# A change to a kernel

A Trainium2 kernel in raw Bass. Each change is traced through the code before it is run; then its result is given, and at the end why.

## The inputs

From the reference program:

~~~python
kernel_name = 'mk_vit_tower_cls_d2_tok_img1024_r4_653138'
~~~

The reference program's inputs, by name, type and shape:

~~~text
x: float32 [32, 3, 96, 96]
cls_tok: float32 [1, 1, 256]
L0_tok_cls_token: float32 [1, 1, 256]
L0_tok_cls_pos_embedding: float32 [1, 1, 256]
L0_tok_ln1_g: float32 [768]
L0_tok_ln1_b: float32 [768]
L0_tok_W: float32 [768, 256]
L0_tok_bias: float32 [256]
L0_tok_ln2_g: float32 [256]
L0_tok_ln2_b: float32 [256]
L0_attn_w_qkv: float32 [384, 256]
L0_attn_w_proj: float32 [256, 256]
L0_attn_q_gain: float32 [16]
L0_ffn_gate_w: float32 [8, 256]
L0_ffn_shared_gate: float32 [512, 256]
L0_ffn_shared_up: float32 [512, 256]
L0_ffn_shared_down: float32 [256, 512]
L0_ffn_r_gate: float32 [8, 512, 256]
L0_ffn_r_up: float32 [8, 512, 256]
L0_ffn_r_down: float32 [8, 256, 512]
L1_attn_wq: float32 [256, 256]
L1_attn_bq: float32 [256]
L1_attn_wk: float32 [256, 256]
L1_attn_bk: float32 [256]
L1_attn_wv: float32 [256, 256]
L1_attn_bv: float32 [256]
L1_attn_wo: float32 [256, 256]
L1_attn_bo: float32 [256]
L1_ffn_qweights: int32 [6, 256, 256]
L1_ffn_scales: float32 [6, 256, 16]
L1_ffn_biases: float32 [6, 256]
L1_ffn_lora_a: float32 [6, 32, 256]
L1_ffn_lora_b: float32 [6, 256, 32]
L1_ffn_ln_gamma: float32 [3, 256]
L1_ffn_ln_beta: float32 [3, 256]
~~~

## The kernel

This version passes the check below. Parts that the changes do not touch are left out, as marked.

~~~python
from contextlib import ExitStack
import numpy as np
import concourse.bass as bass
from concourse import mybir
ALU = mybir.AluOpType
ACT = mybir.ActivationFunctionType
AX = mybir.AxisListType
F32 = mybir.dt.float32
BF16 = mybir.dt.bfloat16
I32 = mybir.dt.int32
U32 = mybir.dt.uint32
P = 128
IMAGES = 32
GRID = 6
PATCHES = GRID * GRID
SEQ = PATCHES + 2
D = 256
KD = D // P
PATCH_DIM = 3 * 16 * 16
KP = PATCH_DIM // P
TOKENS = SEQ * IMAGES
NT = (TOKENS + P - 1) // P
PATCH_TILES = PATCHES * IMAGES // P
PADDED = NT * P
POS_TILE = P // IMAGES
HEADS, KV_HEADS, HD = 16, 4, 16
# ... lines 27 to 32 left out
EXPERTS = 8
EXPERT_COLS = 2 * KD * F + KF * D
SLOT_TILES = (PADDED - EXPERTS) // P + EXPERTS
FFN_BLOCKS = 3
LORA = 32
ROUND = 1.5 * 2.0 ** 23
LN_EPS = 1e-5
F32_EPS = float(np.finfo(np.float32).eps)
def constants():
# ... lines 42 to 56 left out
    ident = np.eye(P)
    upper = (np.arange(P)[:, None] < np.arange(P)[None]).astype(np.float32)
    ones = np.ones((P, P))
    half = np.arange(P) // KEYPAD
    den = np.concatenate([np.repeat((half == i)[:, None], HD, 1) for i in range(2)], 1)
    left8 = np.tile(EXPERTS - np.arange(EXPERTS), (P, 1))
    below = np.tile((np.arange(EXPERTS)[None, :] < np.arange(EXPERTS)[:, None]).reshape(1, -1), (P, 1))
# ... lines 64 to 70 stand in the diff
        cols.append(a)
        where[name] = (at, a.shape[1])
        at += a.shape[1]
    c["tables"] = np.concatenate(cols, 1)
    s = seq[::IMAGES][:SEQ]
# ... lines 76 to 83 left out
class Signal:
    CREDIT = 2
    def __init__(self, nc, ctx, name, after=None, count=0):
        self.sem = after.sem if after else ctx.enter_context(nc.semaphore(name))
        self.start = after.start + count if after else self.CREDIT
    def done(self, tile):
        return tile + 1 + self.start
    def free(self, tile, depth=2):
        return tile + 1 + self.start - depth
class Transfers:
    def __init__(self, nc, ctx, name):
        self.sem = ctx.enter_context(nc.semaphore(name))
    def done(self, n):
        return 16 * n + 32
class Load:
    def __init__(self, nc, ctx, name, transfers):
        self.sem, self.all = ctx.enter_context(nc.semaphore("loaded_" + name)), 16 * transfers
class Steps:
    def __init__(self, nc, ctx, name):
        self.sem = ctx.enter_context(nc.semaphore(name))
        self.base, self.k, self.total, self.looping = 0, 0, 0, False
    def loop(self, first, steps):
        self.total += self.k
        self.first, self.steps, self.k, self.looping = first, steps, 0, True
    def turn(self, j):
        if self.looping:
            self.base, self.k = self.total + (j - self.first) * self.steps, 0
    def close(self, turns):
        assert self.k == self.steps, (self.k, self.steps)
        self.total += turns * self.steps
        self.base, self.k, self.looping = self.total, 0, False
    def one(self):
        self.k += 1
        return 1
    def sofar(self):
        return self.base + self.k
def tower(nc, ins, out):
    ctx = ExitStack()
    with ctx:
        def sb(name, shape, dt=F32):
            return ctx.enter_context(nc.sbuf_tensor(name, shape, dt))
# ... lines 125 to 134 stand in the diff
            transfers.append(s)
            return s
        def signal(name, after=None, count=0):
            s = Signal(nc, ctx, name, after, count)
            if after is None:
                signals.append(s)
            return s
        def view(region, at, *shape):
            n = int(np.prod(shape))
            letters = "abcd"[:len(shape)]
            ap = region[:, at:at + n]
            if len(shape) == 1:
                return ap
            return ap.rearrange(f"p ({' '.join(letters)}) -> p {' '.join(letters)}", **dict(zip(letters, shape)))
        psum = ctx.enter_context(nc.psum_tensor("psum", [P, 8, 512], F32))
        tab = sb("tab", [P, TABLES["tables"].shape[1]])
        def table(name):
            a, n = WHERE[name]
            return tab[:, a:a + n]
        rot = table("rot").rearrange("p (t c d) -> p t c d", t=NT, c=2)
        ident, upper, ones = table("ident"), table("upper"), table("ones")
        den_ones, left8 = table("den"), table("left8")
# ... lines 157 to 162 stand in the diff
        ownb = sb("ownb", [P, 8 * IMAGES], BF16)
        identb = sb("identb", [P, P], BF16)
        h = sb("h", [P, NT, D])
        hst = sb("hst", [P, NT, 2])
        rstd = sb("rstd", [P, NT])
        var_eps = sb("var_eps", [P, NT])
        minus_half = sb("minus_half", [P, 32])
        bn6 = sb("bn6", [P, 2, 2, 6])
        hst6 = sb("hst6", [P, NT, 6])
        gate = sb("gate", [P, 1])
        zeros = sb("zeros", [P, D])
        front = sb("front", [P, PATCH_TILES * PATCH_DIM + PATCH_TILES * D + KP * D])
# ... lines 175 to 183 left out
        ring = sb("ring", [P, 5632])
# ... lines 185 to 188 left out
        moved = view(front, 0, NT, D)
# ... lines 190 to 340 left out
        rstd_ready = [signal(f"rstd_ready{i}") for i in range(5)]
        def rows_ready(dve, step, n):
            dve.wait_ge(step.sem, step.sofar())
            nc.vector.memset(gate[:, :], 0.0)
            for t in range(NT):
                nc.vector.bn_aggr(hst[:, t, :], hst6[:, t, :]).then_inc(step.sem, step.one())
            dve.wait_ge(step.sem, step.sofar())
            nc.vector.tensor_scalar(var_eps[:, :], hst[:, :, 1], LN_EPS, None, ALU.add).then_inc(hst_ready[n].sem, 1)
        def rows_rstd(pool, n):
            pool.wait_ge(hst_ready[n].sem, hst_ready[n].done(0))
            nc.gpsimd.tensor_tensor(rstd[:, :], var_eps[:, :], minus_half[:, 0:NT], ALU.pow).then_inc(rstd_ready[n].sem, 1)
# ... lines 352 to 411 left out
            def turn(j, us):
                n = len(us)
                pool.wait_ge(tok_stats.sem, tok_stats.done(j))
                nc.gpsimd.tensor_tensor(tok_rstd[:, 0:n], tok_var[:, 0:n], minus_half[:, 0:n], ALU.pow).then_inc(tok_rstd_ready.sem, 1)
                pool.wait_ge(tok_stats2.sem, tok_stats2.done(j))
                nc.gpsimd.tensor_tensor(tok_rstd2[:, 0:n], tok_var2[:, 0:n], minus_half[:, 0:n], ALU.pow).then_inc(tok_rstd2_ready.sem, 1)
# ... lines 418 to 443 left out
            def turn(j, us):
                for u in us:
                    t = 2 * j + u
                    act.wait_ge(tok_turned.sem, tok_turned.done(t))
                    act.wait_ge(tok_projected.sem, tok_projected.free(t))
                    nc.scalar.copy(tok_xT[u][:, 0:4, :], psum[:, 2 * u, :])
                    nc.scalar.copy(tok_xT[u][:, 4:KP, :], psum[:, 2 * u + 1, 0:2 * P]).then_inc(tok_xT_ready.sem, 1)
# ... lines 451 to 532 left out
    minus_half[:, 0:1].rearrange("p (a o) -> p a o", o=1).to_broadcast((P, 2, HK)), ALU.pow).then_inc(qkv_rs_ready.sem, 1)
# ... lines 534 to 765 left out
        MOE_CHUNKS = [(a, min(2 * P, TOKENS - a)) for a in range(0, TOKENS, 2 * P)]
        MOE_EARLY = 3
        SHARED_EARLY = 2 * MOE_EARLY
        GROUPS = 2 * len(MOE_CHUNKS) + SLOT_TILES
# ... lines 770 to 794 left out
        moe_normed, moe_turned, moe_xT_ready = Count("moe_normed"), Count("moe_turned"), Count("moe_xT_ready")
        moe_logits, moe_top_ready, moe_tanh = Count("moe_logits"), Count("moe_top_ready"), Count("moe_tanh")
        moe_score_ready, moe_scaled = Count("moe_score_ready"), Count("moe_scaled")
        upto_ready, ranked, slots_ready = Count("upto_ready"), Count("ranked"), Count("slots_ready")
        experts_of_ready = Count("experts_of_ready")
        gate_done, up_done, silu_done, hidden_done = Count("gate_done"), Count("up_done"), Count("silu_done"), Count("hidden_done")
        sh_down, sh_added = Count("sh_down"), Count("sh_added")
        sl_turned, sl_xT_ready = Count("sl_turned"), Count("sl_xT_ready")
        sl_hidden_turned, sl_hT_ready = Count("sl_hidden_turned"), Count("sl_hT_ready")
        sl_down, sl_y_ready = Count("sl_down"), Count("sl_y_ready")
        rows_moved = sem("rows_moved")
        rows_back = [sem(f"rows_back{c}") for c in range(NT // 2)]
# ... lines 807 to 822 left out
        def moe_vector(dve, step):
# ... lines 824 to 904 left out
            for g in range(GROUPS + 1):
# ... lines 906 to 909 left out
                if g >= 1 and slot_step(g - 1) is not None:
                    t = slot_step(g - 1)
                    dve.wait_ge(sl_down.sem, sl_down.done(t))
                    if t >= 2:
                        dve.wait_ge(slot_out[t % 2], 16 * (t // 2))
                    nc.vector.tensor_copy(sl_y[t % 2], psum[:, 2, 0:D]).then_inc(sl_y_ready.sem, 1)
                if g >= 1 and shared_step(g - 1) is not None and shared_step(g - 1)[1] == 1:
# ... lines 917 to 930 stand in the diff
            pool.wait_ge(zeroed.sem, zeroed.all)
            for t in range(NT):
                pool.wait_ge(moe_scaled.sem, moe_scaled.done(t))
                nc.gpsimd.indirect_dma_start(xs_dram, bass.IndirectOffsetOnAxis(ap=slot_of[:, t:t + 1], axis=0),
                                             moved[:, t, :], None).then_inc(rows_moved, 16)
            pool.wait_ge(rows_moved, 16 * NT)
            pool.wait_ge(slot_out[0], 16 * ((SLOT_TILES + 1) // 2))
# ... lines 938 to 954 left out
            sp.dma_start(l1_bias[:, :], ins["l1_bias"]).then_inc(l_l1.sem, 16)
# ... lines 956 to 960 left out
            sp.dma_start(ffn_q, ins["ffn_q"]).then_inc(l_ffn.sem, 16)
            sp.dma_start(ffn_s, ins["ffn_s"]).then_inc(l_ffn.sem, 16)
# ... lines 963 to 1126 left out
        l1_wT = front[:, 8192:9216].bitcast(BF16).rearrange("p (k d) -> p k d", k=KD)
        l1_bias = sb("l1_bias", [P, 6])
# ... lines 1129 to 1133 left out
        ffn_q = view(experts, 0, 3072).bitcast(I32)
        ffn_s = view(experts, 3072, 3072)
        ffn_w = view(experts, 3072, 2 * FFN_BLOCKS, KD, D)
        l1_x = view(experts, 6144, NT, D)
        l1_f = view(experts, 8704, 6, PADDED)
        l1_s = view(experts, 16384, NT, HEADS * IMAGES)
        l1_xT = experts[:, 21504:22784].bitcast(BF16).rearrange("p (k n) -> p k n", k=KD)
        l1_o = view(front, 3840, NT, D)
        small = sb("small", [P, 48])
        w_amax = sb("w_amax", [P, 8])
        w_s = sb("w_s", [P, 8])
        w_inv = sb("w_inv", [P, 8])
        b_s = sb("b_s", [P, 6])
        b_inv = sb("b_inv", [P, 6])
        b_off = sb("b_off", [P, 6])
        peak_in = sb("peak_in", [P, 3])
        peak_row = sb("peak_row", [P, 1])
        peak_diag = sb("peak_diag", [P, 3])
        peaks = sb("peaks", [P, 3])
        tile_peak = sb("tile_peak", [P, NT])
# ... lines 1154 to 1157 left out
        l1_w_ready = signal("l1_w_ready")
        peak_cand = signal("peak_cand")
# ... lines 1160 to 1166 stand in the diff
            nc.vector.tensor_reduce(peak_row[0:n, :], psum[0:n, 7, 0:P], AX.X, ALU.max).then_inc(step.sem, step.one())
            dve.wait_ge(step.sem, step.sofar())
            nc.vector.tensor_scalar(peak_diag[0:n, 0:n], ident[0:n, 0:n], peak_row[0:n, 0:1], None, ALU.mult).then_inc(peak_diag_ready.sem, 1)
            dve.wait_ge(peak_spread.sem, peak_spread.done(i))
            nc.vector.tensor_copy(peaks[:, 0:n], psum[:, 7, 0:n]).then_inc(step.sem, step.one())
            dve.wait_ge(step.sem, step.sofar())
        def peak_tensor(pe, which, n):
            i = BINS[which]
            pe.wait_ge(peak_cand.sem, peak_cand.done(i))
            nc.tensor.transpose(psum[0:n, 7, 0:P], peak_in[:, 0:n], ident).then_inc(peak_turned.sem, 1)
            pe.wait_ge(peak_diag_ready.sem, peak_diag_ready.done(i))
            nc.tensor.matmul(psum[:, 7, 0:n], ones[0:n, :], peak_diag[0:n, 0:n], start=True, stop=True).then_inc(peak_spread.sem, 1)
# ... lines 1179 to 1205 left out
        def l1_weights_tensor(pe, t):
# ... lines 1207 to 1210 left out
            if i == 0:
                pe.wait_ge(sh_added.sem, sh_added.done(MOE_EARLY - 1))
            else:
                pe.wait_ge(l1_w_ready.sem, l1_w_ready.done(i - 1))
            bank = psum[:, 3, :].bitcast(BF16)
            for k in range(KD):
# ... lines 1217 to 1357 stand in the diff
        sm_v = [sm(1, u) for u in range(2)]
        sm_r = [sm(2, u) for u in range(2)]
# ... lines 1360 to 1372 left out
        sm_whole = signal("sm_whole")
        sm_power = signal("sm_power")
# ... lines 1375 to 1381 stand in the diff
        def by_head(ap):
            return ap.rearrange("p (g n) -> p g n", g=HEADS)
# ... lines 1384 to 1390 stand in the diff
            nc.vector.memset(pow_b[:, :], 127.0 * 2.0 ** 23).then_inc(step.sem, step.one())
            nc.vector.reciprocal(small[:, 24:25], peaks[:, 0:1]).then_inc(step.sem, step.one())
            nc.vector.tensor_tensor(small[:, 25:26], small[:, 9:10], small[:, 10:11], ALU.mult).then_inc(step.sem, step.one())
            dve.wait_ge(step.sem, step.sofar())
            nc.vector.tensor_scalar(kq, small[:, 24:25], 127.0, None, ALU.mult).then_inc(step.sem, step.one())
            nc.vector.scalar_tensor_tensor(aw_s, peaks[:, 0:1], HD ** -0.5 / 127.0, small[:, 25:26], ALU.mult, ALU.mult).then_inc(step.sem, step.one())
# ... lines 1397 to 1483 left out
        def l1_softmax_scalar(act):
            act.wait_ge(sm_scale_ready.sem, sm_scale_ready.done(0))
            with act.Fori(0, NT // 2) as j:
# ... lines 1487 to 1496 left out
                for u in range(2):
                    act.wait_ge(sm_poly.sem, sm_poly.done(2 * j + u))
                    nc.scalar.activation(sm_z[u], sm_z[u], ACT.Relu, bias=cq_i).then_inc(sm_relu.sem, 1)
        pv_f = [view(ring, u * N1, N1) for u in range(2)]
        pv_b = [view(ring, 1024 + u * N1 // 2, N1 // 2).bitcast(BF16) for u in range(2)]
        pv_t = [view(ring, 1536 + u * N1 // 2, N1 // 2).bitcast(BF16) for u in range(2)]
        pv_v = [view(ring, 2048 + u * P, P).bitcast(BF16).rearrange("p (c n) -> p c n", c=KD) for u in range(2)]
# ... lines 1504 to 1514 stand in the diff
            nc.vector.reciprocal(small[:, 44:45], peaks[:, 0:1]).then_inc(step.sem, step.one())
            nc.vector.scalar_tensor_tensor(ps_vs, peaks[:, 0:1], 1.0 / (128.0 * 127.0), small[:, 11:12], ALU.mult, ALU.mult).then_inc(step.sem, step.one())
            dve.wait_ge(step.sem, step.sofar())
            nc.vector.tensor_scalar(k_inv, small[:, 44:45], 127.0, None, ALU.mult).then_inc(pv_scale_ready.sem, 1)
            step.loop(0, 2)
            with dve.Fori(0, NT // 2) as j:
                step.turn(j)
# ... lines 1522 to 1559 left out
            peak_tensor(pe, "probs", 1)
# ... lines 1561 to 1649 left out
        def l1_out_tensor(pe):
# ... lines 1651 to 1654 left out
            with pe.Fori(0, NT // 2) as j:
                for u in range(2):
# ... lines 1657 to 1659 left out
                    for k in range(KD):
                        tr = nc.tensor.transpose(psum[:, 4 + u, :].bitcast(BF16)[:, k * P:(k + 1) * P], o_b[u][:, k * P:(k + 1) * P], identb[:, :])
# ... lines 1662 to 1669 left out
        B = FFN_BLOCKS
# ... lines 1671 to 1674 left out
        ffn_xT = view(experts, 16384, KD, PADDED)
# ... lines 1676 to 1680 left out
        ffn_mean = sb("ffn_mean", [P, B])
# ... lines 1682 to 1696 stand in the diff
            a, n = FFN_CHUNKS[c]
# ... lines 1698 to 1704 stand in the diff
                    if n >= 2:
                        pe.wait_ge(lora_stored.sem, lora_stored.done(n - 2))
                    nc.tensor.matmul(psum[:, 5 + n % 2, 0:D], lora_a[0:LORA, i, k * P:(k + 1) * P], lora_b[0:LORA, i, :], start=True, stop=False)
                    nc.tensor.matmul(psum[:, 5 + n % 2, 0:D], ident, ffn_w[:, i, k, :], start=False, stop=True).then_inc(lora_added.sem, 1)
            pe.wait_ge(l_ffn_cols.sem, l_ffn_cols.all)
            pe.wait_ge(lora_stored.sem, lora_stored.done(2 * B * KD - 1))
            for c in range(KD):
                tr = nc.tensor.transpose(psum[:, 5, c * 4 * B:(c + 1) * 4 * B], ffn_in[:, c * P:(c + 1) * P], ident[0:4 * B, 0:4 * B])
            tr.then_inc(ffn_cols_turned.sem, 1)
            pe.wait_ge(ffn_cols_ready.sem, ffn_cols_ready.done(0))
            nc.tensor.matmul(psum[:, 6, 0:4 * B * KD], ones, ffn_cols[:, :, :], start=True, stop=True).then_inc(ffn_cols_summed.sem, 1)
        def lora_scalar(act):
            for i in range(2 * B):
                for k in range(KD):
                    n = KD * i + k
                    act.wait_ge(lora_added.sem, lora_added.done(n))
                    total = lora_sum[:, i // 2, k:k + 1] if i % 2 == 0 else None
# ... lines 1722 to 1724 left out
            act.wait_ge(lora_stored.sem, lora_stored.done(2 * B * KD - 1))
            nc.scalar.mul(lora_mean[:, :, :], lora_sum[:, :, :], -1.0 / D).then_inc(lora_meaned.sem, 1)
            act.wait_ge(lora_meaned.sem, lora_meaned.done(0))
            for b in range(B):
                for k in range(KD):
                    nc.scalar.activation(ffn_w[:, 2 * b, k, :], ffn_w[:, 2 * b, k, :], ACT.Identity, bias=lora_mean[:, b, k:k + 1]).then_inc(ffn_w_ready.sem, 1)
# ... lines 1731 to 1739 stand in the diff
            nc.vector.tensor_reduce(ffn_mean[:, :], sums, AX.X, ALU.add).then_inc(step.sem, step.one())
            dve.wait_ge(step.sem, step.sofar())
            nc.vector.scalar_tensor_tensor(ffn_first_b[:, :, :], ffn_mean[:, :].rearrange("p (b o) -> p b o", o=1).to_broadcast((P, B, KD)),
                                           -1.0 / D, ffn_cols[:, 0:2 * B:2, :], ALU.mult, ALU.add).then_inc(ffn_bias_ready.sem, 1)
        def ffn_vector(dve, step):
            dve.wait_ge(rstd_ready[3].sem, rstd_ready[3].done(0))
# ... lines 1746 to 1820 left out
            def summed(n):
                pe.wait_ge(ffn_squared.sem, ffn_squared.done(n))
                if n >= 2:
                    pe.wait_ge(ffn_var_ready.sem, ffn_var_ready.done(n - 2))
                for u in range(2):
                    for k in range(KD):
                        mm = nc.tensor.matmul(psum[:, 2 + n % 2, u:u + 1], ffn_sq[n % 2][:, k, u * P:(u + 1) * P], ones[:, 0:1],
                                              start=(k == 0), stop=(k == KD - 1))
                mm.then_inc(ffn_summed.sem, 1)
# ... lines 1830 to 1931 left out
        def _(pool):
            setup_pool(pool)
            tok_pool(pool)
            qkv_pool(pool)
# ... lines 1936 to 1942 stand in the diff
        @block.scalar
        def _(act):
            tok_scalar(act)
            qkv_scalar(act)
# ... lines 1947 to 1955 stand in the diff
            ffn_scalar(act)
        @block.tensor
        def _(pe):
            setup_tensor(pe)
            tok_tensor(pe)
            qkv_tensor(pe)
# ... lines 1962 to 1970 stand in the diff
        @block.vector
        def _(dve):
            step = Steps(nc, ctx, "vector_steps")
            setup_vector(dve, step)
            tok_vector(dve, step)
            qkv_vector(dve, step)
# ... lines 1977 to 1982 stand in the diff
            l1_softmax_vector(dve, step)
# ... lines 1984 to 2033 left out
~~~

## The check

Each version is built for the chip and then run in the instruction-level simulator with its race detector on. The run must end, and the outputs must be finite and agree with the reference within bounds. A version can fail by a data race, a semaphore race, a deadlock, NaN or inf, wrong values, a read of memory that it has not written, or a refusal by the build. The simulator fills memory that was never written with NaN and refuses most reads of bytes that still belong to an earlier tile.

## Change 1, to the kernel above

~~~diff
--- before.py
+++ after.py
@@ -64,7 +64,8 @@
     slots = np.tile(np.arange(SLOT_TILES), (P, 1))
     parts = [("rot", rot), ("ident", ident), ("upper", upper), ("ones", ones), ("den", den), ("left8", left8),
              ("below", below), ("slots", slots),
-             ("kv_own", np.arange(P)[:, None] // 32 == np.arange(KV_HEADS)[None])]
+             ("kv_own", np.arange(P)[:, None] // 32 == np.arange(KV_HEADS)[None]),
+             ("odd_even", np.arange(P)[:, None] // HD % 2 == np.arange(2)[None])]
     at, cols, where = 0, [], {}
     for name, a in parts:
         a = a.astype(np.float32)
@@ -125,10 +126,11 @@
         def sem(name):
             return ctx.enter_context(nc.semaphore(name))
         class Count:
-            def __init__(self, name):
-                self.sem = ctx.enter_context(nc.semaphore(name))
+            def __init__(self, name, after=None, total=0):
+                self.sem = after.sem if after else ctx.enter_context(nc.semaphore(name))
+                self.start = after.start + total if after else 0
             def done(self, n):
-                return n + 1
+                return self.start + n + 1
         signals, transfers = [], []
         def transfer(name):
             s = Transfers(nc, ctx, name)
@@ -157,6 +159,7 @@
         below = table("below").rearrange("p (e f) -> p e f", e=EXPERTS)
         slot_ids = table("slots")
         kv_own = table("kv_own")
+        odd_even = table("odd_even")
         maskf = sb("maskf", [P, 4 * SEQ])
         maskb = sb("maskb", [P, 4 * SEQ], BF16)
         ownf = sb("ownf", [P, 8 * IMAGES])
@@ -917,14 +920,6 @@
                     shared_added(shared_step(g - 1)[0])
                 if g < GROUPS and slot_step(g) is not None:
                     l1_weights_vector(dve, step, slot_step(g))
-            for c in range(NT // 2):
-                dve.wait_ge(rows_back[c], 32)
-                dve.wait_ge(sh_added.sem, sh_added.done(c))
-                nc.vector.tensor_tensor(h[:, 2 * c:2 * c + 2, :], h[:, 2 * c:2 * c + 2, :], moved[:, 2 * c:2 * c + 2, :], ALU.add).then_inc(step.sem, step.one())
-                dve.wait_ge(step.sem, step.sofar())
-                for u in range(2):
-                    nc.vector.bn_stats(hst6[:, 2 * c + u, :], h[:, 2 * c + u, :]).then_inc(step.sem, step.one())
-            rows_ready(dve, step, 2)
         def moe_pool(pool):
             rows_rstd(pool, 1)
             pool.wait_ge(slots_ready.sem, slots_ready.done(0))
@@ -1160,7 +1155,7 @@
         peak_turned = signal("peak_turned")
         peak_diag_ready = signal("peak_diag_ready")
         peak_spread = signal("peak_spread")
-        BINS = {"x": 0, "qkv": 1, "scores": 2, "probs": 3, "out": 4}
+        BINS = {"x": 0, "qk": 1, "scores": 2, "probs": 3, "out": 4}
         def peak(dve, step, which, n):
             i = BINS[which]
             dve.wait_ge(peak_turned.sem, peak_turned.done(i))
@@ -1217,141 +1212,185 @@
                 for c in range(2):
                     tr = nc.tensor.transpose(bank[:, k * D + c * P:k * D + c * P + P], l1_wi[i][:, c, k * P:(k + 1) * P], identb[:, :])
             tr.then_inc(l1_w_turned.sem, 1)
-        l1_xb = [view(ring, u * P, P).bitcast(BF16) for u in range(2)]
-        l1_x_ready = signal("l1_x_ready")
-        l1_x_turned = signal("l1_x_turned")
-        l1_xT_ready = signal("l1_xT_ready")
-        l1_projected = signal("l1_projected")
-        l1_f_ready = signal("l1_f_ready")
-        b_off_ready = signal("b_off_ready")
-        CHUNKS = [(0, 512), (512, 512), (1024, 256)]
+        XBANK = [0, 1, 2, 6, 4]
+        l1_xq = [view(ring, u * 2 * D, KD, 2 * P) for u in range(2)]
+        l1_qb = front[:, 0:1280].bitcast(BF16).rearrange("p (c n) -> p c n", c=KD)
+        l1_kb = front[:, 1280:3840].bitcast(BF16).rearrange("p (c h n) -> p c h n", c=KD, h=2)
+        x_cand = sb("x_cand", [P, NT // 2])
+        f_cand = sb("f_cand", [P, 3, 6])
+        neg_mr = sb("neg_mr", [P, NT])
+        round_b = sb("round_b", [P, 1])
+        row_var, row_rstd, row_ready = Count("row_var"), Count("row_rstd"), Count("row_ready")
+        l1_x_done, l1_x_turned = Count("l1_x_done"), Count("l1_x_turned")
+        x_inv_ready, b_off_ready = Count("x_inv_ready"), Count("b_off_ready")
+        l1_xq_ready, l1_xT_ready = Count("l1_xq_ready"), Count("l1_xT_ready")
+        l1_projected, l1_f_ready = Count("l1_projected"), Count("l1_f_ready")
+        qk_inv_ready, qk_biased, qk_ready = Count("qk_inv_ready"), Count("qk_biased"), Count("qk_ready")
+        l1_scored, l1_s_ready, l1_s_peaked = Count("l1_scored"), Count("l1_s_ready"), Count("l1_s_peaked")
+        CHUNKS = [(0, 512), (512, 512), (1024, TOKENS - 1024)]
+        PIECES = [(m, a, n) for a, n in CHUNKS for m in range(4)] + [(m, a, n) for a, n in CHUNKS for m in (4, 5)]
+        PIECE_BANKS = [5, 3, 0, 1, 2, 6, 4]
+        HALVES = [(0, 640), (640, TOKENS - 640)]
         x_s, q_s, aw_s, x0, bq_i, cq_i = (small[:, i:i + 1] for i in range(6))
+        def l1_rows_vector(dve, step):
+            nc.vector.memset(round_b[:, :], ROUND)
+            def summed(c):
+                dve.wait_ge(rows_back[c], 32)
+                dve.wait_ge(sh_added.sem, sh_added.done(c))
+                nc.vector.tensor_tensor(h[:, 2 * c:2 * c + 2, :], h[:, 2 * c:2 * c + 2, :], moved[:, 2 * c:2 * c + 2, :], ALU.add).then_inc(step.sem, step.one())
+                dve.wait_ge(step.sem, step.sofar())
+                for t in (2 * c, 2 * c + 1):
+                    nc.vector.bn_stats(hst6[:, t, :], h[:, t, :]).then_inc(step.sem, step.one())
+                dve.wait_ge(step.sem, step.sofar())
+                nc.vector.memset(gate[:, :], 0.0)
+                for t in (2 * c, 2 * c + 1):
+                    nc.vector.bn_aggr(hst[:, t, :], hst6[:, t, :]).then_inc(step.sem, step.one())
+                dve.wait_ge(step.sem, step.sofar())
+                nc.vector.tensor_scalar(var_eps[:, 2 * c:2 * c + 2], hst[:, 2 * c:2 * c + 2, 1], LN_EPS, None, ALU.add).then_inc(row_var.sem, 1)
+            def centred(c):
+                dve.wait_ge(row_rstd.sem, row_rstd.done(c))
+                nc.vector.scalar_tensor_tensor(neg_mr[:, 2 * c:2 * c + 2], hst[:, 2 * c:2 * c + 2, 0], -1.0, rstd[:, 2 * c:2 * c + 2],
+                                               ALU.mult, ALU.mult).then_inc(row_ready.sem, 1)
+            def peaked(c):
+                dve.wait_ge(l1_x_done.sem, l1_x_done.done(2 * c + 1))
+                nc.vector.tensor_reduce(x_cand[:, c:c + 1], l1_x[:, 2 * c:2 * c + 2, :], AX.XY, ALU.max, apply_absolute_value=True).then_inc(step.sem, step.one())
+            for c in range(NT // 2):
+                summed(c)
+                if c >= 2:
+                    centred(c - 2)
+                if c >= 3:
+                    peaked(c - 3)
+            centred(3)
+            peaked(2)
+            centred(4)
+            peaked(3)
+            peaked(4)
+            nc.vector.memset(l1_qb[:, :, TOKENS:PADDED], 0.0)
+            nc.vector.memset(l1_kb[:, :, :, TOKENS:PADDED], 0.0)
+            dve.wait_ge(step.sem, step.sofar())
+            nc.vector.tensor_reduce(peak_in[:, 0:1], x_cand[:, :], AX.X, ALU.max).then_inc(peak_cand.sem, 1)
+            peak(dve, step, "x", 1)
+        def l1_rows_pool(pool):
+            for c in range(NT // 2):
+                pool.wait_ge(row_var.sem, row_var.done(c))
+                nc.gpsimd.tensor_tensor(rstd[:, 2 * c:2 * c + 2], var_eps[:, 2 * c:2 * c + 2], minus_half[:, 0:2], ALU.pow).then_inc(row_rstd.sem, 1)
+        def l1_rows_scalar(act):
+            for c in range(NT // 2):
+                act.wait_ge(row_ready.sem, row_ready.done(c))
+                for t in (2 * c, 2 * c + 1):
+                    nc.scalar.activation(l1_x[:, t, :], h[:, t, :], ACT.Identity, bias=neg_mr[:, t:t + 1], scale=rstd[:, t:t + 1]).then_inc(l1_x_done.sem, 1)
+        def l1_rows_tensor(pe):
+            for c in range(NT // 2):
+                pe.wait_ge(l1_x_done.sem, l1_x_done.done(2 * c + 1))
+                for u in range(2):
+                    for k in range(KD):
+                        tr = nc.tensor.transpose(psum[:, XBANK[c], k * 2 * P + u * P:k * 2 * P + (u + 1) * P], l1_x[:, 2 * c + u, k * P:(k + 1) * P], ident)
+                tr.then_inc(l1_x_turned.sem, 1)
+            peak_tensor(pe, "x", 1)
         def l1_project_vector(dve, step):
-            dve.wait_ge(rstd_ready[2].sem, rstd_ready[2].done(0))
+            nc.vector.tensor_scalar(x_s, peaks[:, 0:1], 1.0 / 127.0, None, ALU.mult).then_inc(step.sem, step.one())
+            dve.wait_ge(step.sem, step.sofar())
+            nc.vector.reciprocal(small[:, 8:9], x_s).then_inc(x_inv_ready.sem, 1)
+            nc.vector.tensor_scalar(b_s[:, :], w_s[:, 0:6], x_s, None, ALU.mult).then_inc(step.sem, step.one())
+            dve.wait_ge(step.sem, step.sofar())
+            nc.vector.reciprocal(b_inv[:, :], b_s[:, :]).then_inc(step.sem, step.one())
+            dve.wait_ge(step.sem, step.sofar())
+            nc.vector.tensor_tensor(b_off[:, :], l1_bias[:, :], b_inv[:, :], ALU.mult).then_inc(step.sem, step.one())
+            dve.wait_ge(step.sem, step.sofar())
+            nc.vector.tensor_scalar(b_off[:, :], b_off[:, :], ROUND, ROUND, ALU.add, ALU.subtract).then_inc(step.sem, step.one())
+            dve.wait_ge(step.sem, step.sofar())
+            nc.vector.tensor_tensor(b_off[:, :], b_off[:, :], b_s[:, :], ALU.mult).then_inc(b_off_ready.sem, 1)
+            for c in range(NT // 2):
+                dve.wait_ge(l1_xq_ready.sem, l1_xq_ready.done(c))
+                nc.vector.tensor_scalar(l1_xT[:, :, c * 2 * P:(c + 1) * 2 * P], l1_xq[c % 2], ROUND, None, ALU.subtract).then_inc(l1_xT_ready.sem, 1)
+            def peaked(i):
+                m, a, n = PIECES[i]
+                dve.wait_ge(l1_f_ready.sem, l1_f_ready.done(i))
+                j = 2 * (a // 512) + m % 2
+                nc.vector.tensor_reduce(f_cand[:, m // 2, j:j + 1], l1_f[:, m, a:a + n], AX.X, ALU.max, apply_absolute_value=True).then_inc(step.sem, step.one())
+            for i in range(12):
+                peaked(i)
+            dve.wait_ge(step.sem, step.sofar())
+            nc.vector.tensor_reduce(peak_in[:, 0:2], f_cand[:, 0:2, :], AX.X, ALU.max).then_inc(peak_cand.sem, 1)
+            peak(dve, step, "qk", 2)
+            nc.vector.tensor_scalar(small[:, 9:11], peaks[:, 0:2], 1.0 / 127.0, None, ALU.mult).then_inc(step.sem, step.one())
+            dve.wait_ge(step.sem, step.sofar())
+            nc.vector.reciprocal(small[:, 12:14], small[:, 9:11]).then_inc(qk_inv_ready.sem, 1)
+            for i, (a, n) in enumerate(HALVES):
+                dve.wait_ge(qk_biased.sem, qk_biased.done(2 * i + 1))
+                for m in range(2):
+                    nc.vector.tensor_scalar(l1_kb[:, :, m, a:a + n], l1_f[:, 2:4, a:a + n], ROUND, odd_even[:, m:m + 1], ALU.subtract, ALU.mult)
+                nc.vector.tensor_scalar(l1_qb[:, :, a:a + n], l1_f[:, 0:2, a:a + n], ROUND, None, ALU.subtract).then_inc(qk_ready.sem, 1)
+            for i in range(12, 18):
+                peaked(i)
+            dve.wait_ge(step.sem, step.sofar())
+            nc.vector.tensor_reduce(peak_in[:, 1:2], f_cand[:, 2:3, :], AX.XY, ALU.max).then_inc(step.sem, step.one())
+        def l1_project_scalar(act):
+            act.wait_ge(x_inv_ready.sem, x_inv_ready.done(0))
+            for c in range(NT // 2):
+                act.wait_ge(l1_x_turned.sem, l1_x_turned.done(c))
+                if c >= 2:
+                    act.wait_ge(l1_xT_ready.sem, l1_xT_ready.done(c - 2))
+                nc.scalar.activation(l1_xq[c % 2], psum[:, XBANK[c], :].rearrange("p (k n) -> p k n", k=KD), ACT.Identity,
+                                     bias=round_b[:, :], scale=small[:, 8:9]).then_inc(l1_xq_ready.sem, 1)
+            act.wait_ge(b_off_ready.sem, b_off_ready.done(0))
+            for i, (m, a, n) in enumerate(PIECES):
+                act.wait_ge(l1_projected.sem, l1_projected.done(i))
+                nc.scalar.activation(l1_f[:, m, a:a + n], psum[:, PIECE_BANKS[i % 7], 0:n], ACT.Identity,
+                                     bias=b_off[:, m:m + 1], scale=b_s[:, m:m + 1]).then_inc(l1_f_ready.sem, 1)
+            act.wait_ge(qk_inv_ready.sem, qk_inv_ready.done(0))
+            for a, n in HALVES:
+                for m in (1, 0):
+                    nc.scalar.activation(l1_f[:, 2 * m:2 * m + 2, a:a + n], l1_f[:, 2 * m:2 * m + 2, a:a + n], ACT.Identity,
+                                         bias=round_b[:, :], scale=small[:, 12 + m:13 + m]).then_inc(qk_biased.sem, 1)
+        def l1_project_tensor(pe):
+            pe.wait_ge(l1_w_ready.sem, l1_w_ready.done(3))
+            pe.wait_ge(l1_xq_ready.sem, l1_xq_ready.done(NT // 2 - 1))
+            for i, (m, a, n) in enumerate(PIECES):
+                pe.wait_ge(l1_xT_ready.sem, l1_xT_ready.done(min((a + 511) // (2 * P), NT // 2 - 1)))
+                if i >= 7:
+                    pe.wait_ge(l1_f_ready.sem, l1_f_ready.done(i - 7))
+                for k in range(KD):
+                    mm = nc.tensor.matmul(psum[:, PIECE_BANKS[i % 7], 0:n], l1_wT[:, k, m * P:(m + 1) * P], l1_xT[:, k, a:a + n], start=(k == 0), stop=(k == KD - 1))
+                mm.then_inc(l1_projected.sem, 1)
+            peak_tensor(pe, "qk", 2)
+        def score_banks(t):
+            return psum[:, 4 * (t % 2):4 * (t % 2) + 4, 0:P]
+        def l1_score_vector(dve, step):
             for t in range(NT):
-                nc.vector.tensor_scalar(l1_x[:, t, :], h[:, t, :], hst[:, t, 0:1], rstd[:, t:t + 1], ALU.subtract, ALU.mult).then_inc(step.sem, step.one())
-            dve.wait_ge(step.sem, step.sofar())
-            nc.vector.tensor_reduce(peak_in[:, 0:1], l1_x, AX.XY, ALU.max, apply_absolute_value=True).then_inc(peak_cand.sem, 1)
-            peak(dve, step, "x", 1)
-            nc.vector.tensor_scalar(x_s, peaks[:, 0:1], 1.0 / 127.0, None, ALU.mult).then_inc(step.sem, step.one())
-            dve.wait_ge(step.sem, step.sofar())
-            nc.vector.reciprocal(small[:, 8:9], x_s).then_inc(step.sem, step.one())
-            nc.vector.tensor_scalar(b_s[:, :], w_s[:, 0:6], x_s, None, ALU.mult).then_inc(step.sem, step.one())
-            dve.wait_ge(step.sem, step.sofar())
-            nc.vector.tensor_scalar(l1_x, l1_x, small[:, 8:9], ROUND, ALU.mult, ALU.add).then_inc(step.sem, step.one())
-            nc.vector.reciprocal(b_inv[:, :], b_s[:, :]).then_inc(step.sem, step.one())
-            dve.wait_ge(step.sem, step.sofar())
-            nc.vector.tensor_tensor(b_off[:, :], l1_bias[:, :], b_inv[:, :], ALU.mult).then_inc(step.sem, step.one())
-            dve.wait_ge(step.sem, step.sofar())
-            nc.vector.tensor_scalar(b_off[:, :], b_off[:, :], ROUND, ROUND, ALU.add, ALU.subtract).then_inc(step.sem, step.one())
-            dve.wait_ge(step.sem, step.sofar())
-            nc.vector.tensor_tensor(b_off[:, :], b_off[:, :], b_s[:, :], ALU.mult).then_inc(b_off_ready.sem, 1)
-            with dve.Fori(0, NT // 2) as j:
-                for u in range(2):
-                    t = 2 * j + u
-                    dve.wait_ge(l1_x_turned.sem, l1_x_turned.free(t))
-                    nc.vector.tensor_scalar(l1_xb[u], l1_x[:, t, :], ROUND, None, ALU.subtract).then_inc(l1_x_ready.sem, 1)
-            dve.wait_ge(l1_f_ready.sem, l1_f_ready.done(17))
-            for c in range(3):
-                r = nc.vector.tensor_reduce(peak_in[:, c:c + 1], l1_f[:, 2 * c:2 * c + 2, 0:TOKENS], AX.XY, ALU.max, apply_absolute_value=True)
-            r.then_inc(peak_cand.sem, 1)
-            peak(dve, step, "qkv", 3)
-            nc.vector.tensor_scalar(small[:, 9:12], peaks[:, 0:3], 1.0 / 127.0, None, ALU.mult).then_inc(step.sem, step.one())
-            dve.wait_ge(step.sem, step.sofar())
-            nc.vector.reciprocal(small[:, 12:15], small[:, 9:12]).then_inc(step.sem, step.one())
-            dve.wait_ge(step.sem, step.sofar())
-            for c in range(3):
-                nc.vector.tensor_scalar(l1_f[:, 2 * c:2 * c + 2, :], l1_f[:, 2 * c:2 * c + 2, :], small[:, 12 + c:13 + c], ROUND, ALU.mult, ALU.add).then_inc(step.sem, step.one())
-            dve.wait_ge(step.sem, step.sofar())
-            nc.vector.memset(l1_f[:, :, TOKENS:PADDED], ROUND).then_inc(step.sem, step.one())
-            dve.wait_ge(step.sem, step.sofar())
-        def l1_project_tensor(pe):
-            peak_tensor(pe, "x", 1)
-            pe.wait_ge(l1_w_ready.sem, l1_w_ready.done(3))
-            with pe.Fori(0, NT // 2) as j:
-                for u in range(2):
-                    t = 2 * j + u
-                    pe.wait_ge(l1_x_ready.sem, l1_x_ready.done(t))
-                    pe.wait_ge(l1_xT_ready.sem, l1_xT_ready.free(t))
-                    for k in range(KD):
-                        tr = nc.tensor.transpose(psum[:, 4 + u, :].bitcast(BF16)[:, k * P:(k + 1) * P], l1_xb[u][:, k * P:(k + 1) * P], identb[:, :])
-                    tr.then_inc(l1_x_turned.sem, 1)
-            pe.wait_ge(l1_xT_ready.sem, l1_xT_ready.done(NT - 1))
-            i = 0
-            for m in range(6):
-                for a, n in CHUNKS:
-                    if i >= 4:
-                        pe.wait_ge(l1_f_ready.sem, l1_f_ready.done(i - 4))
-                    for k in range(KD):
-                        mm = nc.tensor.matmul(psum[:, i % 4, 0:n], l1_wT[:, k, m * P:(m + 1) * P], l1_xT[:, k, a:a + n], start=(k == 0), stop=(k == KD - 1))
-                    mm.then_inc(l1_projected.sem, 1)
-                    i += 1
-            peak_tensor(pe, "qkv", 3)
-        def l1_project_scalar(act):
-            with act.Fori(0, NT // 2) as j:
-                for u in range(2):
-                    t = 2 * j + u
-                    act.wait_ge(l1_x_turned.sem, l1_x_turned.done(t))
-                    nc.scalar.copy(l1_xT[:, :, bass.ds(t * P, P)],
-                                   psum[:, 4 + u, :].bitcast(BF16)[:, 0:D].rearrange("p (k c) -> p k c", k=KD)).then_inc(l1_xT_ready.sem, 1)
-            act.wait_ge(b_off_ready.sem, b_off_ready.done(0))
-            i = 0
-            for m in range(6):
-                for a, n in CHUNKS:
-                    act.wait_ge(l1_projected.sem, l1_projected.done(i))
-                    nc.scalar.activation(l1_f[:, m, a:a + n], psum[:, i % 4, 0:n], ACT.Identity,
-                                         bias=b_off[:, m:m + 1], scale=b_s[:, m:m + 1]).then_inc(l1_f_ready.sem, 1)
-                    i += 1
-        l1_q = [view(ring, u * P, P).bitcast(BF16).rearrange("p (c n) -> p c n", c=KD) for u in range(2)]
-        l1_kt = [view(ring, 256 + u * P, P).bitcast(BF16).rearrange("p (c n) -> p c n", c=KD) for u in range(2)]
-        l1_kb = [view(ring, 512 + u * 1024, 1024).bitcast(BF16).rearrange("p (c s g n) -> p c s g n", c=KD, s=POS_TILE, g=8) for u in range(2)]
-        l1_staged = signal("l1_staged")
-        l1_scored = signal("l1_scored", after=l1_projected, count=18)
-        l1_s_ready = signal("l1_s_ready")
-        def l1_score_vector(dve, step):
-            step.loop(0, 2)
-            with dve.Fori(0, NT // 2) as j:
-                step.turn(j)
-                for u in range(2):
-                    t = 2 * j + u
-                    dve.wait_ge(l1_scored.sem, l1_scored.free(t))
-                    dve.wait_ge(l1_staged.sem, l1_staged.free(t))
-                    nc.vector.tensor_scalar(l1_q[u], l1_f[:, 0:2, bass.ds(t * P, P)], ROUND, None, ALU.subtract)
-                    nc.vector.tensor_scalar(l1_kt[u], l1_f[:, 2:4, bass.ds(t * P, P)], ROUND, None, ALU.subtract).then_inc(step.sem, step.one())
-                    dve.wait_ge(step.sem, step.sofar())
-                    for c in range(KD):
-                        w = nc.vector.tensor_tensor(
-                            l1_kb[u][:, c],
-                            l1_kt[u][:, c, :].rearrange("p (s o n) -> p s o n", s=POS_TILE, o=1).to_broadcast((P, POS_TILE, 8, IMAGES)),
-                            ownb[:, :].rearrange("p (o g n) -> p o g n", o=1, g=8).to_broadcast((P, POS_TILE, 8, IMAGES)), ALU.mult)
-                    w.then_inc(l1_staged.sem, 1)
-                for u in range(2):
-                    t = 2 * j + u
-                    dve.wait_ge(l1_s_ready.sem, l1_s_ready.done(t))
-                    nc.vector.tensor_reduce(tile_peak[:, bass.ds(t, 1)], l1_s[:, t, :], AX.X, ALU.max, apply_absolute_value=True)
-            step.close(NT // 2)
-            nc.vector.memset(gate[:, :], 0.0).then_inc(step.sem, step.one())
+                dve.wait_ge(l1_s_ready.sem, l1_s_ready.done(t))
+                nc.vector.tensor_reduce(tile_peak[:, t:t + 1], l1_s[:, t, :], AX.X, ALU.max, apply_absolute_value=True).then_inc(l1_s_peaked.sem, 1)
+            dve.wait_ge(l1_s_peaked.sem, l1_s_peaked.done(NT - 1))
             dve.wait_ge(step.sem, step.sofar())
             nc.vector.tensor_reduce(peak_in[:, 0:1], tile_peak[:, :], AX.X, ALU.max).then_inc(peak_cand.sem, 1)
-            peak(dve, step, "scores", 1)
+            peak(dve, step, "scores", 2)
+            nc.vector.tensor_scalar(small[:, 11:12], peaks[:, 1:2], 1.0 / 127.0, None, ALU.mult).then_inc(step.sem, step.one())
+            dve.wait_ge(step.sem, step.sofar())
+            nc.vector.reciprocal(small[:, 14:15], small[:, 11:12]).then_inc(step.sem, step.one())
+            dve.wait_ge(step.sem, step.sofar())
+            nc.vector.tensor_scalar(l1_f[:, 4:6, 0:TOKENS], l1_f[:, 4:6, 0:TOKENS], small[:, 14:15], ROUND, ALU.mult, ALU.add).then_inc(step.sem, step.one())
+            nc.vector.memset(l1_f[:, 4:6, TOKENS:PADDED], ROUND).then_inc(step.sem, step.one())
+            dve.wait_ge(step.sem, step.sofar())
         def l1_score_tensor(pe):
-            with pe.Fori(0, NT // 2) as j:
-                for u in range(2):
-                    t = 2 * j + u
-                    pe.wait_ge(l1_staged.sem, l1_staged.done(t))
-                    pe.wait_ge(l1_s_ready.sem, l1_s_ready.free(t))
+            pe.wait_ge(l1_f_ready.sem, l1_f_ready.done(17))
+            for t in range(NT):
+                pe.wait_ge(qk_ready.sem, qk_ready.done(t // 5))
+                if t >= 2:
+                    pe.wait_ge(l1_s_ready.sem, l1_s_ready.done(t - 2))
+                for c in range(KD):
                     for s in range(POS_TILE):
-                        for c in range(KD):
-                            mm = nc.tensor.matmul(psum[32 * s:32 * s + 32, u, c * 256:(c + 1) * 256],
-                                                  l1_q[u][:, c, 32 * s:32 * s + 32], l1_kb[u][:, c, s], start=True, stop=True)
-                    mm.then_inc(l1_scored.sem, 1)
-            peak_tensor(pe, "scores", 1)
+                        a = t * P + 32 * s
+                        for r in range(4):
+                            rows_r = slice(32 * r, 32 * r + 32)
+                            mm = nc.tensor.matmul(psum[32 * s:32 * s + 32, 4 * (t % 2) + r, c * 64:(c + 1) * 64],
+                                                  l1_qb[rows_r, c, a:a + 32], l1_kb[rows_r, c, :, a:a + 32], start=True, stop=True)
+                mm.then_inc(l1_scored.sem, 1)
+            peak_tensor(pe, "scores", 2)
         def l1_score_scalar(act):
-            with act.Fori(0, NT // 2) as j:
-                for u in range(2):
-                    t = 2 * j + u
-                    act.wait_ge(l1_scored.sem, l1_scored.done(t))
-                    nc.scalar.copy(l1_s[:, t, :], psum[:, u, :]).then_inc(l1_s_ready.sem, 1)
+            for t in range(NT):
+                act.wait_ge(l1_scored.sem, l1_scored.done(t))
+                nc.scalar.copy(l1_s[:, t, :].rearrange("p (c r x) -> p r c x", c=KD, r=4),
+                               score_banks(t).rearrange("p r (c x) -> p r c x", c=KD)).then_inc(l1_s_ready.sem, 1)
         N1 = HEADS * IMAGES
         sm = lambda i, u: view(ring, (2 * i + u) * N1, N1)
         sm_a = [sm(0, u) for u in range(2)]
@@ -1375,7 +1414,6 @@
         sm_done = signal("sm_done")
         sm_scale_ready = signal("sm_scale_ready")
         kq, x0_inv, x0_add, x30, x0_neg, k_e, rs_aw = (small[:, i:i + 1] for i in range(16, 23))
-        round_b = sb("round_b", [P, 1])
         pow_b = sb("pow_b", [P, 1])
         C0 = 0.35815147
         consts3 = sb("consts3", [P, 3])
@@ -1384,7 +1422,6 @@
         def over_keys(ap):
             return ap.rearrange("p (g o) -> p g o", o=1).to_broadcast((P, HEADS, IMAGES))
         def l1_softmax_vector(dve, step):
-            nc.vector.memset(round_b[:, :], ROUND)
             nc.vector.memset(consts3[:, 0:1], -0.6931)
             nc.vector.memset(consts3[:, 1:2], 0.96963238 / C0)
             nc.vector.memset(consts3[:, 2:3], 1.0 / C0)
@@ -1504,11 +1541,11 @@
         pv_vt = [view(ring, 2304 + u * P, P).bitcast(BF16) for u in range(2)]
         pv_scale_ready = signal("pv_scale_ready")
         pv_quant = signal("pv_quant", after=sm_quant, count=NT)
-        pv_v_staged = signal("pv_v_staged", after=l1_x_ready, count=NT)
-        pv_v_turned = signal("pv_v_turned", after=l1_x_turned, count=NT)
-        pv_v_ready = signal("pv_v_ready", after=l1_xT_ready, count=NT)
+        pv_v_staged = signal("pv_v_staged")
+        pv_v_turned = signal("pv_v_turned")
+        pv_v_ready = signal("pv_v_ready")
         pv_p_ready = signal("pv_p_ready")
-        pv_multiplied = signal("pv_multiplied", after=l1_scored, count=NT)
+        pv_multiplied = signal("pv_multiplied")
         pv_o_ready = signal("pv_o_ready")
         k_inv, ps_vs, a_s, a_inv = (small[:, i:i + 1] for i in (40, 41, 42, 43))
         def l1_pv_vector(dve, step):
@@ -1682,15 +1719,18 @@
         ffn_first_b = sb("ffn_first_b", [P, B, KD])
         lora_sum = sb("lora_sum", [P, B, KD])
         lora_mean = sb("lora_mean", [P, B, KD])
-        ffn_dequant, ffn_scaled = Count("ffn_dequant"), Count("ffn_scaled")
-        lora_added, lora_stored, lora_meaned = Count("lora_added"), Count("lora_stored"), Count("lora_meaned")
-        ffn_w_ready = Count("ffn_w_ready")
-        ffn_cols_turned, ffn_cols_ready = Count("ffn_cols_turned"), Count("ffn_cols_ready")
-        ffn_cols_summed, ffn_bias_ready = Count("ffn_cols_summed"), Count("ffn_bias_ready")
-        ffn_entered, ffn_turned, ffn_xT_ready = Count("ffn_entered"), Count("ffn_turned"), Count("ffn_xT_ready")
-        ffn_first, ffn_squared, ffn_summed = Count("ffn_first"), Count("ffn_squared"), Count("ffn_summed")
-        ffn_var_ready, ffn_rs_ready, ffn_spread = Count("ffn_var_ready"), Count("ffn_rs_ready"), Count("ffn_spread")
-        ffn_normed, ffn_gelu, ffn_second, ffn_added = Count("ffn_normed"), Count("ffn_gelu"), Count("ffn_second"), Count("ffn_added")
+        ffn_dequant, ffn_scaled = Count("ffn_dequant", moe_normed, NT), Count("ffn_scaled", moe_turned, NT)
+        lora_added, lora_stored = Count("lora_added", moe_xT_ready, NT), Count("lora_stored", moe_scaled, NT)
+        lora_meaned, ffn_w_ready = Count("lora_meaned", moe_tanh, 1), Count("ffn_w_ready", moe_logits, NT)
+        ffn_cols_turned, ffn_cols_ready = Count("ffn_cols_turned", moe_top_ready, 1), Count("ffn_cols_ready", moe_score_ready, 1)
+        ffn_cols_summed, ffn_bias_ready = Count("ffn_cols_summed", ranked, 1), Count("ffn_bias_ready", upto_ready, 1)
+        ffn_entered, ffn_turned = Count("ffn_entered", sl_turned, SLOT_TILES), Count("ffn_turned", sl_xT_ready, SLOT_TILES)
+        ffn_xT_ready = Count("ffn_xT_ready", sl_hidden_turned, SLOT_TILES)
+        ffn_first, ffn_squared = Count("ffn_first", gate_done, GROUPS), Count("ffn_squared", silu_done, GROUPS)
+        ffn_summed, ffn_var_ready = Count("ffn_summed", up_done, GROUPS), Count("ffn_var_ready", hidden_done, GROUPS)
+        ffn_rs_ready, ffn_spread = Count("ffn_rs_ready", sl_hT_ready, SLOT_TILES), Count("ffn_spread", sl_down, SLOT_TILES)
+        ffn_normed, ffn_gelu = Count("ffn_normed", sl_y_ready, SLOT_TILES), Count("ffn_gelu", sh_down, NT // 2)
+        ffn_second, ffn_added = Count("ffn_second", sh_added, NT // 2), Count("ffn_added")
         ffn_rest_ready = Count("ffn_rest_ready")
         out_stored = sem("out_stored")
         def tiles_of_chunk(c):
@@ -1698,7 +1738,7 @@
             return [(a // P + u, min(P, n - u * P)) for u in range(2)]
         def lora_tensor(pe):
             pe.wait_ge(l_lora.sem, l_lora.all)
-            pe.wait_ge(ffn_scaled.sem, ffn_scaled.done(0))
+            pe.wait_ge(ffn_scaled.sem, ffn_scaled.done(2 * B - 1))
             for i in range(2 * B):
                 for k in range(KD):
                     n = KD * i + k
@@ -1731,9 +1771,13 @@
         def lora_pool(pool):
             pool.wait_ge(l_ffn.sem, l_ffn.all)
             ffn_f = view(experts, 0, 3072)
-            nc.gpsimd.tensor_scalar(ffn_f, ffn_q, 1.0 / 7.5, -1.0, ALU.mult, ALU.add).then_inc(ffn_dequant.sem, 1)
-            pool.wait_ge(ffn_dequant.sem, ffn_dequant.done(0))
-            nc.gpsimd.tensor_tensor(ffn_s, ffn_s, ffn_f, ALU.mult).then_inc(ffn_scaled.sem, 1)
+            for i in range(2 * B):
+                w = slice(i * KD * D, (i + 1) * KD * D)
+                nc.gpsimd.tensor_scalar(ffn_f[:, w], ffn_q[:, w], 1.0 / 7.5, -1.0, ALU.mult, ALU.add).then_inc(ffn_dequant.sem, 1)
+            pool.wait_ge(ffn_dequant.sem, ffn_dequant.done(2 * B - 1))
+            for i in range(2 * B):
+                w = slice(i * KD * D, (i + 1) * KD * D)
+                nc.gpsimd.tensor_tensor(ffn_s[:, w], ffn_s[:, w], ffn_f[:, w], ALU.mult).then_inc(ffn_scaled.sem, 1)
         def lora_vector(dve, step):
             dve.wait_ge(ffn_cols_summed.sem, ffn_cols_summed.done(0))
             sums = psum[:, 6, 0:4 * B * KD].rearrange("p (m c) -> p m c", c=KD)[:, 0:2 * B:2, :]
@@ -1936,7 +1980,7 @@
             att_pool(pool)
             out_pool(pool)
             moe_pool(pool)
-            rows_rstd(pool, 2)
+            l1_rows_pool(pool)
             lora_pool(pool)
             l1_softmax_pool(pool)
             ffn_pool(pool)
@@ -1947,9 +1991,10 @@
             att_scalar(act)
             out_scalar(act)
             moe_scalar(act)
-            lora_scalar(act)
+            l1_rows_scalar(act)
             l1_project_scalar(act)
             l1_score_scalar(act)
+            lora_scalar(act)
             l1_softmax_scalar(act)
             l1_pv_scalar(act)
             l1_out_scalar(act)
@@ -1962,9 +2007,10 @@
             att_tensor(pe)
             out_tensor(pe)
             moe_tensor(pe)
-            lora_tensor(pe)
+            l1_rows_tensor(pe)
             l1_project_tensor(pe)
             l1_score_tensor(pe)
+            lora_tensor(pe)
             l1_pv_tensor(pe)
             l1_out_tensor(pe)
             ffn_tensor(pe)
@@ -1977,6 +2023,7 @@
             att_vector(dve, step)
             out_vector(dve, step)
             moe_vector(dve, step)
+            l1_rows_vector(dve, step)
             l1_project_vector(dve, step)
             l1_score_vector(dve, step)
             lora_vector(dve, step)
~~~

### Trace

1. Hunks in order.
 - Table `odd_even` [P,2] added; `Count` gains `after`/`total`.
 - The tail of `moe_vector` (sum, bn_stats, `rows_ready(…,2)`) is removed; `BINS` renames "qkv" to "qk".
 - New `l1_rows_*`: `h`, `hst`, `rstd`, `l1_x`, banks 0, 1, 2, 6, 4.
 - New `l1_project_*`: ring 0:1024, `l1_xT`, `l1_f`, seven banks, `f_cand`, `peak_in`.
 - New `l1_score_*`: `l1_qb` at front 0:1280, `l1_kb` at 1280:3840, all eight banks.
 - The `round_b` allocation and memset move earlier; three `pv_*` signals and `pv_multiplied` get their own semaphores.
 - The ffn/lora Counts ride on moe Counts; `lora_pool` is split in six; the call order puts LoRA after the scores.

2. Sizes. TOKENS = 38·32 = 1216, NT = 10, PADDED = 1280, SLOT_TILES = 1272//128 + 8 = 17, GROUPS = 27. `MOE_CHUNKS` has 5 entries, equal to NT//2.

3. Rows loop. At c=0, `summed(0)` waits `rows_back[0]` 32 and `sh_added` 1, adds, waits its own step, runs bn_stats, waits, runs bn_aggr, waits, then increments `row_var`. Pool waits `row_var` 1 and writes `rstd[:,0:2]`. At c=2, `centred(0)` waits `row_rstd` 1. At c=3, `peaked(0)` waits `l1_x_done` 2, which ScalarE reaches after `row_ready` 1, already incremented at c=2. The tail runs centred(3), peaked(2), centred(4), peaked(3), peaked(4); each peak follows its centring, so no cycle forms. `rstd` reaches ScalarE through VectorE's wait on `row_rstd`.

4. Removed waits. `rstd_ready[2]` lost both its increment (`rows_rstd(pool, 2)`) and its wait. `rows_back` and `sh_added` waits reappear in `summed`. The Pool gather behind `rows_back` stands in `moe_pool`, issued before `l1_rows_pool`.

5. Does the `l1_qb`/`l1_kb` memset hit `moved` (front 0:2560) while it is read? Each add on `moved` increments `step`, and `summed` waits `step.sofar()` before its bn_stats. All five are complete before the memsets. `l1_o` starts at 3840. Whether another left-out tensor lives in front 2560:3840 is not shown.

6. Row transposes. For each c the columns are k·256+u·128, ending at 512: one bank. `l1_x_done` descends from VectorE work after all of `moe_vector`, and ScalarE's moe work precedes it, so old readers of banks 0, 1, 2, 4, 6 are finished. Bank 3, used by `l1_weights_tensor`, is avoided here; the pieces reach it only after `l1_w_ready.done(3)`.

7. Quantised x. ScalarE writes `l1_xq[c%2]` ([P,2,256], 512 floats each, ring 0:512 and 512:1024). From c=2 it waits `l1_xT_ready.done(c-2)`. At c=4 that is value 3, VectorE's third copy from the same slot. `round_b` has no increment of its own; ScalarE's first use comes behind `x_inv_ready`, raised after VectorE had passed several waits on later work of its own.

8. Pieces. The PE wait index is (a+511)//256: 1 for a=0, 3 for a=512, min(5,4)=4 for a=1024; each covers its columns. Seven banks are recycled with `l1_f_ready.done(i-7)`; piece 7 (bank 5) waits value 1. Before piece 0, `l1_xq_ready.done(4)` frees every XBANK. The last chunk is 192 wide, so `l1_f` columns 1216:1280 are unwritten. Who reads them? `HALVES` end at 1216; rows 4:6 get the memset to ROUND. No unwritten read appears.

9. Peak of q and k. `f_cand` index j = 2·(a//512)+m%2 runs 0..5, all six written for m//2 = 0, 1 in pieces 0..11. ScalarE issues all 18 pieces before `qk_inv_ready`; VectorE needs only 12 for it, and PE needs `l1_f_ready` up to 11 to issue piece 17, so PE reaches `peak_tensor(pe,"qk",2)`. ScalarE then rewrites `l1_f` 0:4 in place; VectorE waited `l1_f_ready` through 12 before raising `qk_inv_ready`, which also orders ScalarE's own earlier writes. Pieces 12..17 touch m=4, 5 only.

10. Does writing `peak_in[:,1:2]` for v disturb the qk peak? `peak` has already waited `peak_turned` for qk. It is read by the scores transpose with n=2, behind `step.sofar()` and `peak_cand`. `peaks[:,0:1]` remains the score peak that softmax uses, and `small[:,11:12]` is filled from `peaks[:,1:2]` for `ps_vs`. BINS stay 0..4 in call order.

11. Score operands. VectorE's k form subtracts ROUND then multiplies by `odd_even[:, m:m+1]`, an fp32 per-partition scalar. Half 0 waits `qk_biased` 2, half 1 waits 4. PE waits `qk_ready.done(t//5)`: t=4 reads to column 640, t=5 begins there, t=9 reads to 1280 with 1216: zeroed.

12. Row tiles. Matmuls use K rows 32r, output partitions 32s, N=64 (2×32). The Trainium skill warns that two row tiles writing one bank × quadrant collide. Here row r always goes to bank 4·(t%2)+r, so different row tiles never share a bank. c=0 and c=1 share row tile and bank at disjoint columns; each has start=True with nothing to accumulate, so clearing bits leaves the other half's data intact.

13. Layout. A 32-row group holds heads 2r and 2r+1 of chunk c. The mask separates them, giving x = (head parity, key). ScalarE's target `(c r x)` places this at c·256+(2r+h)·32+n, the old head order. Both access patterns are [P,4,2,64], 512 elements.

14. Bank reuse in scores. t=0 waits `l1_f_ready.done(17)`; t=1 uses 4..7, and bank 7's peak read preceded `qk_ready`. t=2 waits `l1_s_ready.done(0)`. The last ScalarE reads of banks 4..7 (t=9) precede `peak_cand` for scores, hence LoRA's bank 5.

15. LoRA order. Pool writes 6×512 = 3072 floats; `ffn_dequant.done(5)` = 16 and `ffn_scaled.done(5)` = 16, starting at 10. PE, ScalarE and VectorE all place LoRA between scores and softmax, so no crossing occurs. Bank 6 is read by `lora_vector` before later VectorE steps; the PV banks are left out. `lora_a`'s location is left out too.

16. Shared semaphores. Totals for `moe_scaled` (NT), `sl_down` and `sl_y_ready` (17) and `sh_added` (5) agree with printed loops. Others, such as `ranked` and `moe_tanh` with total 1, rest on left-out code. LoRA increments on Pool come after `row_var`, behind the finished MoE, so earlier waits cannot be met by them. Semaphore count: about 22 ffn Counts vanish and 8 old l1 signals go, against 17 Counts and 4 pv signals added, so it falls.

17. Numerics. `h·rstd − mean·rstd` differs from the old form by rounding only, and the fused add of ROUND still rounds to integers. Space grows by 33 floats of small tensors plus two table columns; the total cannot be formed.

18. Weighing. No printed line yields a fault. The riskiest new access is the row-tiled score matmul into shared quadrants, closed by the bank index `4 * (t % 2) + r` and `l1_s_ready.done(t - 2)`. The residual risk is the unprinted moe totals and front occupancy. The forecast is that the version passes.

Verdict before the run: it passes the check (chance of passing: 77 in 100).

### Result

The version passed the check.

## Why change 1 passed

A near version failed with a data race:

~~~text
PsumBankConflict: PSUM bank conflict (core 0): DVE READ(psum) and the earlier Activation READ(psum) both use PSUM bank 0, partitions 0-31, and nothing orders them: the earlier instruction is Activation instruction #262 and engine DVE is only synchronized with Activation instructions through #261.
Prior Instruction I-1015 : ACT TensorCopy wait:S[l1_scored]>=1 out=[dt.float32@experts_set+16384:[[24576, 128], [64, 4], [256, 2], [1, 64]]] in=[dt.float32@psum_set:[[4096, 128], [512, 4], [1, 128]]]  update:S[l1_s_ready]++1
[cut]
~~~

From that version to this one:

~~~diff
--- before.py
+++ after.py
@@ -1359,6 +1359,6 @@
         def l1_score_vector(dve, step):
             for t in range(NT):
-                dve.wait_ge(l1_scored.sem, l1_scored.done(t))
-                nc.vector.tensor_reduce(tile_peak[:, t:t + 1], score_banks(t), AX.XY, ALU.max, apply_absolute_value=True).then_inc(l1_s_peaked.sem, 1)
+                dve.wait_ge(l1_s_ready.sem, l1_s_ready.done(t))
+                nc.vector.tensor_reduce(tile_peak[:, t:t + 1], l1_s[:, t, :], AX.X, ALU.max, apply_absolute_value=True).then_inc(l1_s_peaked.sem, 1)
             dve.wait_ge(l1_s_peaked.sem, l1_s_peaked.done(NT - 1))
             dve.wait_ge(step.sem, step.sofar())
@@ -1378,5 +1378,4 @@
                 if t >= 2:
                     pe.wait_ge(l1_s_ready.sem, l1_s_ready.done(t - 2))
-                    pe.wait_ge(l1_s_peaked.sem, l1_s_peaked.done(t - 2))
                 for c in range(KD):
                     for s in range(POS_TILE):
~~~

In the score stage the bank group is reused and two engines want the data, so the easiest break is ScalarE and VectorE reading the same PSUM banks at once.

In the near version both waited only on `l1_scored.done(t)`. ScalarE copied `score_banks(t)` to `l1_s`, while VectorE reduced `score_banks(t)` itself. The message names a DVE read and the Activation copy with `wait:S[l1_scored]>=1`, the copy of t=0, on bank 0, partitions 0-31. The DVE read is likely the reduce of t=0, as the message does not print it.

Here VectorE waits `l1_s_ready.done(t)` and reduces `l1_s[:, t, :]`, which is SBUF and in this stage is written only by the copy that raises that semaphore. Only ScalarE now reads the scores out of PSUM. So PE's remaining wait, `l1_s_ready.done(t - 2)`, is enough before tile t writes banks `4 * (t % 2) + r` again, and the dropped `l1_s_peaked` wait guards nothing in PSUM.

The deciding rule comes from the message and from the Trainium skill's PSUM page: two engines on one bank × quadrant collide, reads against reads included, and it measured exactly that pair. Among the matmuls, different row tiles keep separate banks through `+ r`. What the chip does with this version: not run.

The trace in hindsight. Step 14 carries much of the verdict: it follows bank reuse through `l1_s_ready.done(t - 2)` and takes ScalarE as the reader of the score banks, which the code confirms. It never asks whether VectorE also reads them, and step 18 names the row-tiled matmul as riskiest instead, so the ScalarE and VectorE pair of the near version went unexamined.

Steps 5, 15 and 16 rested on left-out lines: front 2560:3840, the PV banks, and totals such as `ranked`. The run settles for the simulator that none of these fails the check. Recounts agree: `ffn_scaled.done(5)` is 16, and 22 Counts are reused. Step 12's row-tile question on the chip stays open: not run.

To carry over. When a PSUM result gets a second consumer on another engine, check that the two reads of a bank are ordered, or that the second engine reads the SBUF copy behind the copy's semaphore. A shared wait on the matmul orders neither read against the other.
